# A change to a kernel

A Trainium2 kernel in raw Bass. Each change is traced through the code before it is run; then its result is given, and at the end why.

## The inputs

From the reference program:

~~~python
kernel_name = 'mk_hybrid_d1_jaxref_r8_6378d1'
~~~

The reference program's inputs, by name, type and shape:

~~~text
L0_attn_a_x: float32 [2, 1024, 512]
L0_attn_a_bv_q: float32 [4, 128]
L0_attn_a_bv_k: float32 [4, 128]
L0_attn_a_bv_v: float32 [4, 128]
L0_attn_b_Wqkv: float32 [512, 544]
L0_attn_b_Wo: float32 [512, 512]
L0_ffn_weight: float32 [512, 512]
L0_ffn_bias: float32 [512]
L0_ffn_gate_w: float32 [8, 512]
L0_ffn_in_channel_scale: float32 [8, 512]
L0_ffn_out_channel_scale: float32 [8, 512]
~~~

## The kernel

This version passes the check below. Parts that the changes do not touch are left out, as marked.

~~~python
from contextlib import ExitStack
import numpy as np
import concourse.bass as bass
import concourse.mybir as mybir
F32 = mybir.dt.float32
F32R = mybir.dt.float32r
BF16 = mybir.dt.bfloat16
ALU = mybir.AluOpType
ACT = mybir.ActivationFunctionType
AX = mybir.AxisListType
B, T, D = 2, 1024, 512
P = 128
NT = T // P
KT = D // P
CH = 512
NC = T // CH
TPC = CH // P
HA = 4
HB, DH = 32, 16
HP = P // 2
G = HB // 2
GQ = 4
QR = 32
E = 8
EPS = 1e-5
NEG = -1e30
R_SLOPE, R_OFF, R_MAX = 3 * DH, 3 * DH + 2, 3 * DH + 4
R_VALUE = R_SLOPE
NFIX = HP - R_SLOPE
NQS = 3
RS = 64
NPAIR = 3
NPB = 6
WORK = 2 * HA * T + 4 * TPC * CH + KT * CH
NKST = sum(2 * P * (a + 1) for a in range(NT // 2))
LEAD = 4
RATE_PERIOD = 4
MAX_RATE = 3
MOVE_BEHIND = 4
FIRST = 0
TAIL_AT = 52
KEYS_AT = 3
GROUP_ORDER = ("exp", "max", "pv", "exp", "max")
LAG = 2
def plan():
    units, events, count = [], [], {"act": 0, "dve": 0}
    def unit(who, kind, *args):
        count[who] += 1
        units.append(dict(kind=kind, args=args, who=who, order=count[who], k=len(units), slot=len(units) % NPAIR))
        events.append(("unit", units[-1]))
    def step(kind, *args):
        events.append((kind,) + args)
    def norm(b, l, c, stats=TPC):
        for t in range(TPC * (c + 1) - stats, TPC * (c + 1)):
            step("stats", b, l, t)
        step("norm", b, l, c)
    def turn(b, l, c):
        for t in range(TPC * c, TPC * (c + 1), 2):
            unit("act", "turn", b, l, t)
    def outs(b, f, *tiles):
        for t in tiles:
            unit("dve", "out", b, f, t)
            if f == 1 and t % 2 == 1:
                step("store", b, t - 1)
    def head(b):
        norm(b, 0, 0)
        turn(b, 0, 0)
        step("qT", b, 0)
    def sigs(b, m):
        for i in range(0, TPC * (m // HA + 1), 2):
            unit("act", "sig", b, m, i)
    def attn_a(b, first, last, *between):
        between = list(between)
        for m in range(first, last):
            c = m // HA
            for i in range(0, TPC * (c + 1), 2):
                unit("act", "sig", b, m, i)
                if between:
                    between.pop(0)()
            if m >= 1:
                step("weigh", b, m - 1)
    head(0)
    step("va", 0, 0)
    attn_a(0, 0, 1)
    norm(0, 0, 1)
    step("va", 0, 1)
    attn_a(0, 1, 2)
    unit("dve", "small", 0)
    step("channel_scales")
    step("sign")
    for b in range(B):
        if b == 0:
            attn_a(b, 2, 3)
            attn_a(b, 3, HA)
        else:
            step("weigh", b, 2)
            norm(b, 0, 1)
            step("va", b, 1)
        turn(b, 0, 1)
        step("qT", b, 1)
        if b == 0:
            unit("dve", "wT", 0, 0)
            unit("dve", "wT", 0, 1)
            step("halves")
        attn_a(b, HA, HA + 1)
        norm(b, 1, 0)
        attn_a(b, HA + 1, HA + 2)
        turn(b, 1, 0)
        unit("dve", "logits", b, 0, 0)
        attn_a(b, HA + 2, HA + 3, lambda: step("soft", b, 0, 0), lambda: unit("act", "rT", b, 0, 0),
               lambda: unit("dve", "ins", b, 0, 0, 0), lambda: unit("dve", "ins", b, 0, 0, 1))
        attn_a(b, HA + 3, NC * HA, *[lambda t=t: outs(b, 0, t) for t in range(TPC)])
        norm(b, 2, 0)
        step("weigh", b, NC * HA - 1)
        norm(b, 1, 1)
        turn(b, 2, 0)
        unit("dve", "q", b, 0, 0)
        turn(b, 1, 1)
        unit("dve", "logits", b, 0, 1)
        unit("dve", "q", b, 0, 1)
        step("soft", b, 0, 1)
        unit("act", "rT", b, 0, 1)
        unit("dve", "ins", b, 0, 1, 0)
        unit("dve", "ins", b, 0, 1, 1)
        unit("dve", "q", b, 0, 2)
        unit("dve", "q", b, 0, 3)
        step("stack", b, 0)
        step("stack", b, 1)
        outs(b, 0, *range(TPC, NT))
        norm(b, 2, 1)
        unit("act", "k", b, 0)
        unit("act", "v", b, 0)
        first, rest = softmax_events()
        def softmax(e):
            if e[0] == "unit":
                unit("act" if e[1] == "exp" else "dve", e[1], b, *e[2:])
                if e[1] == "mt" and e[2] == 1:
                    step("stack", b, 2)
                if e[1] == "mt" and e[2] == MOVE_BEHIND:
                    step("stack", b, 3)
            else:
                step(e[0], b, *e[1:])
        def some(n):
            for e in first[:n]:
                softmax(e)
            del first[:n]
        turn(b, 2, 1)
        for k in range(KT):
            unit("dve", "q", b, 1, k)
            some(FIRST)
        unit("act", "k", b, 1)
        some(FIRST)
        unit("act", "v", b, 1)
        some(len(first))
        tail = [lambda: norm(b, 3, 0), lambda: turn(b, 3, 0), lambda: unit("dve", "logits", b, 1, 0),
                lambda: step("soft", b, 1, 0), lambda: step("stats", b, 3, TPC),
                lambda: unit("act", "rT", b, 1, 0),
                lambda: unit("dve", "ins", b, 1, 0, 0), lambda: unit("dve", "ins", b, 1, 0, 1),
                lambda: outs(b, 1, 0), lambda: outs(b, 1, 1),
                lambda: step("stats", b, 3, TPC + 1), lambda: outs(b, 1, 2), lambda: outs(b, 1, 3)]
        if b + 1 < B:
            tail += [lambda: None, lambda: norm(b + 1, 0, 0), lambda: None,
                     lambda: turn(b + 1, 0, 0), lambda: step("qT", b + 1, 0)]
        group = 0
        for e in rest:
            softmax(e)
            if e[0] == "pv":
                group += 1
                if group > TAIL_AT and tail:
                    tail.pop(0)()
            if e == ("unit", "ot", NT - 1, 1) and b + 1 < B:
                assert not tail
                step("va", b + 1, 0)
                attn_a(b + 1, 0, 1)
        assert not tail
        norm(b, 3, 1, TPC - 2)
        if b + 1 < B:
            attn_a(b + 1, 1, 2)
        turn(b, 3, 1)
        unit("dve", "logits", b, 1, 1)
        step("soft", b, 1, 1)
        if b + 1 < B:
            sigs(b + 1, 2)
        unit("act", "rT", b, 1, 1)
        unit("dve", "ins", b, 1, 1, 0)
        unit("dve", "ins", b, 1, 1, 1)
        if b + 1 < B:
            step("weigh", b + 1, 1)
            sigs(b + 1, 3)
        outs(b, 1, *range(TPC, NT))
    return units, events
def softmax_events():
    groups = [(qt, half, kt) for qt in range(NT) for half in range(2) for kt in range(qt + 1)]
    extra = [[] for _ in groups]
    at, room_left = len(groups), 0
    first = []
    for qt in reversed(range(NT)):
        start = qt * (qt + 1) - LEAD
        if at > start:
            at, room_left = start, MAX_RATE
        us = [("mt", qt)] + [("max", qt, c, g) for c in reversed(range(qt // TPC + 1)) for g in reversed(range(G))]
        for u in us:
            if room_left == 0:
                at, room_left = at - 1, MAX_RATE - (at % RATE_PERIOD == 0)
            (extra[at] if at >= 0 else first).insert(0, ("unit",) + u)
            if u[0] == "max":
                room_left -= 1
    ev = []
    waiting = []
    for n, (qt, half, kt) in enumerate(groups):
        ahead = extra[n]
        waiting.append((qt, half, kt))
        exps = [("unit", "exp", qt, half, kt, gp) for gp in range(2)]
        for what in GROUP_ORDER:
            if what == "exp":
                ev.append(exps.pop(0))
            elif what == "max" and ahead:
                ev.append(ahead.pop(0))
            elif what == "pv" and len(waiting) > LAG:
                q2, h2, k2 = waiting.pop(0)
                ev.append(("pv", q2, h2, k2))
                ev += after(q2, h2, k2)
        ev += ahead
    for q2, h2, k2 in waiting:
        ev.append(("pv", q2, h2, k2))
        ev += after(q2, h2, k2)
    return first, put_off(ev)
def after(qt, half, kt):
    if kt < qt:
        return []
    return [("late", 1, ("unit", "ot", qt, half))] + ([("late", 2, ("unit", "tt", qt)), ("late", 3, ("unit", "wo", qt))] if half == 1 else [])
def put_off(ev):
    out, late = [], []
    for e in ev:
# ... lines 235 to 237 left out
        out.append(e)
        if e[0] == "pv":
            for x in late:
                x[0] -= 1
# ... lines 242 to 244 left out
def build(nc, x_in, bv_q, bv_k, bv_v, wqkv_in, wo_in, w_in, bias_in, gate_in, ics_in, ocs_in, cq_in, ramp_in, out):
    units, events = plan()
    with ExitStack() as ctx:
        def sb(name, shape, dt=F32):
            return ctx.enter_context(nc.sbuf_tensor(name, shape, dt))
        def psum(name, shape, dt=F32):
            return ctx.enter_context(nc.psum_tensor(name, shape, dt))
        def sem(name):
            return ctx.enter_context(nc.semaphore(name))
# ... lines 254 to 257 left out
        with nc.sbuf_tensor("xn", [P, NT, D], F32) as xn:
            pass
        qT_hi = sb("qT_hi", [P, NC, KT, CH], F32R)
        with nc.sbuf_tensor("work", [P, WORK], F32) as work:
            pass
        with nc.sbuf_tensor("before_early", [P, WORK - KT * CH], F32):
            with nc.sbuf_tensor("q_early", [P, KT, CH], F32R) as q_early:
# ... lines 265 to 268 left out
        with nc.sbuf_tensor("signs", [P, 2, KT, D], F32) as signs:
# ... lines 270 to 273 left out
        wk = sb("wk", [P, KT, 2, HP])
        wo = sb("wo", [P, KT, D])
        wT = sb("wT", [P, KT, D], F32R)
        narrow = sb("narrow", [P, T + 2 * D], F32R)
        rT = narrow[0:RS, 0:T]
        scales = narrow[0:RS, T:T + 2 * D].rearrange("r (a n) -> r a n", a=2)
        gateT = sb("gateT", [P, KT, E])
# ... lines 281 to 312 left out
        NQS_WORDS = G * 2 * P
        assert NQS_WORDS == HA * T == 2 * TPC * CH
        def area(at, *shape):
            n = int(np.prod(shape))
            names = "abcd"[:len(shape)]
            v = work[:, at:at + n]
            if len(shape) > 1:
                v = v.rearrange(f"p ({' '.join(names)}) -> p {' '.join(names)}", **dict(zip(names[1:], shape[1:])))
            return v
# ... lines 322 to 328 left out
        wraw, wsg = signs[:, 0, :, :], signs[:, 1, :, :]
        at = 2 * NQS_WORDS
        bv, hard, bsg, bdf, bnd = (area(at + 3 * P * i, 3, P)[0:HA] for i in range(5))
        at += 15 * P
        qks = area(at, P)[0:HA]
        sel = area(at + P, HA, P)[0:HA]
        at = 2 * NQS_WORDS + 2 * TPC * CH - 2 * D
        gate = area(at, D)[0:E]
        bias1 = area(at + D, D)[0:1]
        scale_raw = area(TPC * CH, 2, D)[0:RS]
        scale_lo = area(TPC * CH + 2 * D, 2, D)[0:RS]
# ... lines 340 to 343 left out
        otS = xnT[:, 0:2, CH:T]
        attT = xnT[:, 2, CH:T]
        att = xnT[:, 3, CH:T]
        pair = [psum(f"pair{i}", [P, 2, CH]) for i in range(NPAIR)]
        aux = [psum(f"aux{i}", [P, CH]) for i in range(2)]
# ... lines 349 to 365 left out
        filled = sem("filled")
        act_took = sem("act_took")
        dve_took = sem("dve_took")
# ... lines 369 to 396 left out
        pv_done = sem("pv_done")
        ot_ready = sem("ot_ready")
        rec_ready = sem("rec_ready")
        block = ctx.enter_context(nc.Block())
        def took_at(u):
            return took[u["who"]], u["order"]
        unit_of = {(u["kind"],) + u["args"]: u for u in units}
        def turned(b, l, t):
            return took_at(unit_of["turn", b, l, t - t % 2])
        def norm_T(l, c):
            return xnT_early if (l, c) == (1, 0) else xnT[:, :, c * CH:(c + 1) * CH]
        norm_order = {e[1:]: n for n, e in enumerate(e for e in events if e[0] == "norm")}
        stats_order = {e[1:]: n for n, e in enumerate(e for e in events if e[0] == "stats")}
        def normed(b, l, t):
            return norm_order[b, l, t // TPC] * TPC + t % TPC + 1
        def ffn_index(b, f, c):
            return (2 * b + f) * NC + c
        def tile_index(b, f, t):
            return (2 * b + f) * NT + t
        def last_max(b, qt):
            return unit_of["max", b, qt, qt // TPC, G - 1]
        def last_exp(b, qt):
            return unit_of["exp", b, qt, 1, qt, 1]
        exp_list = {b: [u for u in units if u["kind"] == "exp" and u["args"][0] == b] for b in range(B)}
        exp_index = {u["k"]: n for b in range(B) for n, u in enumerate(exp_list[b])}
        PV_PER = sum(2 * (q + 1) for q in range(NT))
        MASKS = TPC
        def pv_index(b, qt, half, kt):
            return b * PV_PER + qt * (qt + 1) + half * (qt + 1) + kt
        def diag_widths(c, i):
            return max(i * P - c * CH, 0)
        @block.sync
        def _(eng):
            xv = x_in.rearrange("b (t p) d -> b p t d", p=P)
            ov = out.rearrange("b (t p) d -> b p t d", p=P)
            def move_stack(b, a):
                if b == 0 and a == 0:
                    eng.wait_ge(cq_ready, 1)
                eng.wait_ge(*took_at(unit_of["q", b, a // 2, KT - 1]))
                if a >= NQS:
                    eng.wait_ge(filled, last_exp(b, 2 * (a - NQS) + 1)["k"] + 1)
                for j in range(2):
                    r = j * HP + R_SLOPE
                    for i in range(2):
                        at = (2 * i + j) * NFIX
                        eng.dma_start(qs_words[r:r + NFIX, a % NQS, :, i * P:(i + 1) * P],
                                      cq[at:at + NFIX, :, :].bitcast(F32)).then_inc(stack_moved[a], 16)
                lo = a % 2 * 2 * P
                for hh in range(8):
# ... lines 446 to 453 left out
            for e in events:
                if e[0] == "stack":
                    move_stack(*e[1:])
                elif e[0] == "store":
# ... lines 458 to 460 left out
                    if b + 1 < B:
                        eng.wait_ge(stored[t // 2], 16 * (b + 1))
                        eng.dma_start(x[:, t:t + 2, :], xv[b + 1, :, t:t + 2, :]).then_inc(x_loaded[t // 2], 16)
                elif e[0] == "unit" and e[1]["kind"] == "mt":
                    b, qt = e[1]["args"]
                    eng.wait_ge(*took_at(e[1]))
# ... lines 467 to 474 left out
        def _(eng):
# ... lines 476 to 498 left out
            def pad_weights():
                eng.wait_ge(big_loaded, 16 * 11)
                for j in range(2):
                    for part in range(3):
                        eng.tensor_copy(wk[:, :, j, part * DH:(part + 1) * DH], wqkv[:, :, HB * DH:HB * DH + DH]
                                        ).then_inc(pads_ready, 1)
                eng.tensor_copy(wk[:, :, 0, R_VALUE:HP], wqkv[:, :, HB * DH + DH:]).then_inc(pads_ready, 1)
            def after_norm(b, l, c):
                n = norm_order[b, l, c]
                mine = slice(TPC * c, TPC * (c + 1))
                eng.wait_ge(ln_var, n + 1)
                eng.tensor_tensor(rstd[:, mine], ve[:, mine], neghalf[:, mine], ALU.pow).then_inc(ln_rstd, 1)
                for t in range(TPC):
                    tile = TPC * c + t
                    if l in (1, 3):
                        eng.wait_ge(bias_copied, 1)
                        eng.wait_ge(xn_ready, normed(b, l, tile))
                        eng.tensor_tensor(x[:, tile, :], x[:, tile, :], bias_bc[:, :], ALU.add).then_inc(biased, 1)
            def stage_a_values(b, c):
                eng.wait_ge(setup_out, 2)
                if b > 0 and c == 0:
                    eng.wait_ge(pv_done, b * PV_PER)
                for t in range(TPC * c, TPC * (c + 1)):
                    eng.wait_ge(xn_ready, normed(b, 0, t))
                    eng.tensor_tensor(va[:, t, :], xn[:, t, :], vbc[:, :], ALU.mult).then_inc(va_ready, 1)
            def mask(u):
                b, m, i0 = u["args"]
                c = m // HA
                for i in (i0, i0 + 1):
                    if i >= TPC * c:
                        w = diag_widths(c, i)
                        blk = aw[m % 2][:, i, w:w + P]
                        eng.wait_ge(*took_at(u))
                        eng.affine_select(out=blk, in_=blk, compare_op=ALU.is_ge, fill=0.0, base=0,
                                          pattern=[[1, P]], channel_multiplier=-1).then_inc(aw_masked, 1)
            def stack_keys(b, c):
                eng.wait_ge(keys_step, 5 * (b * NC + c + 1))
                eng.wait_ge(biased, NT * (2 * b + 1))
                for a in (2 * c, 2 * c + 1):
                    n_k = 2 * P * (a + 1)
                    for j in range(2):
                        r = j * HP
                        eng.tensor_tensor(kst[a][r:r + HP, j, :], keys[r:r + HP, 0:n_k], ramp[r:r + HP, T - n_k:T],
                                          ALU.add).then_inc(kst_ready, 1)
                eng.wait_ge(kst_ready, b * NT + (c + 1) * NT // 2)
            for e in events:
# ... lines 545 to 550 left out
                elif e[0] == "halves":
                    eng.wait_ge(*took_at(unit_of["wT", 0, 1]))
                    eng.wait_ge(aw_masked, MASKS * HA)
                    eng.memset(kst_all[HP:P, 0, :].bitcast(F32), 0.0).then_inc(halves_zeroed, 1)
                    eng.wait_ge(halves_zeroed, 1)
                    eng.memset(kst_all[0:HP, 1, :].bitcast(F32), 0.0).then_inc(halves_zeroed, 1)
                    eng.wait_ge(halves_zeroed, 2)
                elif e[0] == "unit" and e[1]["kind"] == "sig":
                    mask(e[1])
                elif e[0] == "unit" and e[1]["kind"] == "k":
                    stack_keys(*e[1]["args"])
        @block.scalar
        def _(eng):
# ... lines 564 to 572 left out
            eng.dma_start(cq_raw, cq_in).then_inc(cq_loaded, 16)
            eng.dma_start(wraw, w_in.rearrange("(o p) h -> p o h", p=P)).then_inc(w_in_sem, 16)
            for kt in range(KT):
                for half in range(2):
                    w = wqkv[:, kt, 0:HB * DH].rearrange("p (m h n) -> p m h n", m=KT, h=2)
                    eng.dma_start(w[:, :, half, :],
                                  wqkv_in[kt * P:(kt + 1) * P, half * D // 2:(half + 1) * D // 2]
                                  .rearrange("p (m n) -> p m n", m=KT)).then_inc(big_loaded, 16)
            eng.dma_start(wqkv[:, :, HB * DH:], wqkv_in.rearrange("(k p) n -> p k n", p=P)[:, :, HB * DH:]
                          ).then_inc(big_loaded, 16)
            eng.dma_start(wo[:, :, :], wo_in.rearrange("(k p) n -> p k n", p=P)).then_inc(big_loaded, 16)
            eng.dma_start(ramp[:, :], ramp_in).then_inc(big_loaded, 16)
            for e in events:
                if e[0] == "sign":
                    eng.wait_ge(w_in_sem, 16)
                    eng.activation(wsg, wraw, ACT.Sign).then_inc(sign_ready, 1)
                if e[0] == "soft":
                    _, b, f, c = e
                    mine = slice(TPC * c, TPC * (c + 1))
                    eng.wait_ge(*took_at(unit_of["logits", b, f, c]))
                    eng.activation(lexp[:, mine, :], lsub[:, mine, :], ACT.Exp).then_inc(exp_ready, 1)
                if e[0] != "unit":
                    continue
                u = e[1]
                kind, args, bank = u["kind"], u["args"], pair[u["slot"]]
                if kind in ("turn", "sig", "rT", "out", "q", "k", "v", "exp"):
                    eng.wait_ge(filled, u["k"] + 1)
                if kind == "turn":
                    _, l, t = args
                    at = t % TPC * P
                    eng.activation(norm_T(l, t // TPC)[:, :, at:at + 2 * P], bank[:, :, :].rearrange("p a (b q) -> p (a b) q", b=2),
                                   ACT.Copy).then_inc(act_took, 1)
                elif kind == "sig":
                    b, m, i = args
                    c = m // HA
                    if m >= 2 and i == 0:
                        eng.wait_ge(av_done, b * HA * NC + m - 1)
                    if i + 1 < TPC * c:
                        eng.activation(aw[m % 2][:, i:i + 2, :], bank[:, :, :], ACT.Sigmoid).then_inc(act_took, 1)
                    else:
                        w0, w1 = diag_widths(c, i), diag_widths(c, i + 1)
                        eng.activation(aw[m % 2][:, i, w0:CH], bank[:, 0, w0:CH], ACT.Sigmoid)
                        eng.activation(aw[m % 2][:, i + 1, w1:CH], bank[:, 1, w1:CH], ACT.Sigmoid).then_inc(act_took, 1)
                elif kind == "rT":
                    c = args[2]
                    eng.activation(rT[:, c * CH:(c + 1) * CH], bank[0:RS, 0, :], ACT.Copy).then_inc(act_took, 1)
                elif kind == "ins":
                    b, f, c, kp = args
                    eng.wait_ge(*took_at(u))
                    if c >= 1 and kp == 0:
                        eng.wait_ge(filled, unit_of["out", b, f, TPC * c - 1]["k"] + 1)
                    eng.activation(h_hi[:, 2 * kp:2 * kp + 2, :], hf[c][:, kp, :, :], ACT.Copy).then_inc(hi_ready, 1)
                elif kind == "out":
                    b, f, t = args
                    if t % TPC >= 2:
                        eng.wait_ge(xf_added, tile_index(b, f, t - 2) + 1)
                    eng.activation(osb[f][t // TPC][:, t % 2, :], bank[:, 1, :], ACT.Copy).then_inc(os_ready, 1)
                elif kind == "q":
                    b, c, k = args
                    eng.activation(qT_hi[:, c, k, :], bank[:, 0, :], ACT.Copy).then_inc(qT_split, 1)
                elif kind == "k":
                    b, c = args
                    if c > 0:
                        eng.wait_ge(filled, unit_of["v", b, c - 1]["k"] + 1)
                        eng.wait_ge(keys_step, 5 * (b * NC + c - 1) + 1)
                    eng.activation(kv, bank[:, 0, :], ACT.Copy).then_inc(act_took, 1)
                elif kind == "v":
                    b, c = args
                    eng.activation(vb[:, TPC * c:TPC * (c + 1), 0:DH],
                                   bank[:, 0, :].rearrange("p (t d) -> p t d", d=P)[:, :, R_VALUE:R_VALUE + DH],
                                   ACT.Copy).then_inc(act_took, 1)
                elif kind == "exp":
                    b, n = args[0], exp_index[u["k"]]
                    if n == KEYS_AT:
                        eng.wait_ge(kst_ready, (b + 1) * NT)
                    if n in (NPB - 2, NPB - 1):
                        eng.wait_ge(stack_moved[0], 16 * 28 * (b + 1))
                        eng.wait_ge(stack_moved[1], 16 * 28 * (b + 1))
                    if n >= NPB:
                        _, qt, half, kt, _ = exp_list[b][n - NPB]["args"]
                        eng.wait_ge(pv_done, pv_index(b, qt, half, kt) + 1)
                    eng.activation(pb[:, n % NPB, :, :], bank[:, :, :], ACT.Exp).then_inc(act_took, 1)
        @block.tensor
        def _(eng):
            def room(u):
                if u["k"] >= NPAIR:
                    eng.wait_ge(*took_at(units[u["k"] - NPAIR]))
            eng.wait_ge(const_ready, 11)
            eng.wait_ge(bind_step, 7)
            eng.transpose(aux[0][:, 0:HA], qks[:, :], ident[0:HA, 0:HA]).then_inc(setup_pe, 1)
            for h in range(HA):
                mm = eng.matmul(aux[1][:, h * P:(h + 1) * P], sel[:, h, :], bnd[:, 2, :], start=True, stop=True)
            mm.then_inc(setup_pe, 1)
            def weigh(b, m):
                c, h = divmod(m, HA)
                n = b * HA * NC + m
                eng.wait_ge(*took_at(unit_of["sig", b, m, TPC * (c + 1) - 2]))
                eng.wait_ge(aw_masked, MASKS * (n + 1))
                eng.wait_ge(va_ready, NT * b + TPC * (c + 1))
                if m >= 2:
                    eng.wait_ge(xa_added, n - 1)
                elif b > 0:
                    eng.wait_ge(ot_ready, 2 * NT * b)
                for t in range(TPC * c, TPC * c + TPC):
                    lo = (t - TPC * c) * P
                    for i in range(t + 1):
                        mm = eng.matmul(aux[n % 2][:, lo:lo + P], aw[m % 2][:, i, lo:lo + P],
                                        va[:, i, h * P:(h + 1) * P], start=(i == 0), stop=(i == t))
                mm.then_inc(av_done, 1)
            def pv(b, qt, half, kt):
                if kt == 0 and qt * 2 + half >= 2:
                    eng.wait_ge(ot_ready, (b * NT + qt) * 2 + half - 1)
                for gp in range(2):
                    u = unit_of["exp", b, qt, half, kt, gp]
                    eng.wait_ge(*took_at(u))
                    for i in range(2):
                        j = 2 * gp + i
                        mm = eng.matmul(aux[half][j * QR:(j + 1) * QR, :], vb[:, kt, :],
                                        pb[:, exp_index[u["k"]] % NPB, i, :], start=(kt == 0), stop=(kt == qt),
                                        tile_position=(0, j * QR))
                mm.then_inc(pv_done, 1)
            for e in events:
                if e[0] == "weigh":
                    weigh(*e[1:])
                if e[0] == "pv":
                    pv(*e[1:])
                if e[0] != "unit":
                    continue
# ... lines 701 to 703 left out
                room(u)
                if kind == "small":
                    eng.wait_ge(small_loaded, 32)
                    eng.matmul(bank[:, 0, :], ones1[:, :], bias1[:, :], start=True, stop=True)
                    for kt in range(KT):
                        mm = eng.transpose(bank[:, 1, kt * E:(kt + 1) * E], gate[:, kt * P:(kt + 1) * P],
                                           ident[0:E, 0:E])
                elif kind == "wT":
                    _, kp = args
                    eng.wait_ge(sign_ready, 1)
                    for kt in (2 * kp, 2 * kp + 1):
                        for o in range(KT):
                            mm = eng.transpose(bank[:, kt % 2, o * P:(o + 1) * P], wsg[:, o, kt * P:(kt + 1) * P],
                                               ident[:, :])
                elif kind == "turn":
                    _, l, t0 = args
                    for t in (t0, t0 + 1):
                        eng.wait_ge(xn_ready, normed(b, l, t))
                        for kt in range(KT):
                            at = (kt % 2 * 2 + t - t0) * P
                            mm = eng.transpose(bank[:, kt // 2, at:at + P], xn[:, t, kt * P:(kt + 1) * P], ident[:, :])
                elif kind == "sig":
                    _, m, i0 = args
                    c, h = divmod(m, HA)
                    eng.wait_ge(qT_ready, (b * NC + c) * HA + h + 1)
                    for i in (i0, i0 + 1):
                        w = diag_widths(c, i)
                        mm = eng.matmul(bank[:, i - i0, w:CH], xnT[:, h, i * P:(i + 1) * P],
                                        qT[:, h, c * CH + w:(c + 1) * CH], start=True, stop=True)
                elif kind == "logits":
                    _, f, c = args
                    for t in range(TPC):
                        tile = TPC * c + t
                        eng.wait_ge(*turned(b, 2 * f + 1, tile))
                        for kt in range(KT):
                            mm = eng.matmul(bank[:, 0, t * E:(t + 1) * E], norm_T(2 * f + 1, c)[:, kt, t * P:(t + 1) * P],
                                            gateT[:, kt, :], start=(kt == 0), stop=(kt == KT - 1))
                elif kind == "rT":
                    _, f, c = args
                    eng.wait_ge(soft_step, 6 * ffn_index(b, f, c) + 6)
                    for t in range(TPC):
                        mm = eng.transpose(bank[0:RS, 0, t * P:(t + 1) * P], rstk[:, TPC * c + t, :], ident[:, :])
                elif kind == "ins":
                    _, f, c, kp = args
                    eng.wait_ge(*took_at(unit_of["rT", b, f, c]))
                    for i in range(2):
                        k = 2 * kp + i
                        mm = eng.matmul(bank[:, i, :], scales[:, 0, k * P:(k + 1) * P], rT[:, c * CH:(c + 1) * CH],
                                        start=True, stop=True)
                elif kind == "out":
                    _, f, t = args
                    eng.wait_ge(lo_ready, 2 * ffn_index(b, f, t // TPC) + 2)
                    eng.matmul(bank[:, 1, :], rT[:, t * P:(t + 1) * P], scales[:, 1, :], start=True, stop=True)
                    parts = [(h, kt) for h in (h_hi, h_lo) for kt in range(KT)]
                    for m, (h, kt) in enumerate(parts):
                        mm = eng.matmul(bank[:, 0, :], h[:, kt, t % TPC * P:(t % TPC + 1) * P], wT[:, kt, :],
                                        start=(m == 0), stop=(m == len(parts) - 1))
                elif kind == "q":
# ... lines 762 to 772 left out
                elif kind == "v":
                    _, c = args
                    eng.wait_ge(*took_at(unit_of["k", b, c]))
                    for t in range(TPC):
                        mm = eng.transpose(bank[:, 0, t * P:(t + 1) * P], kv[:, t * P:(t + 1) * P], ident[:, :])
                elif kind == "max":
                    _, qt, c, g = args
                    w = min(CH, (qt + 1) * P - c * CH)
# ... lines 781 to 790 left out
                elif kind == "mt":
# ... lines 792 to 796 left out
                    mm = eng.transpose(bank[0:HB, 0, 0:P], nmx[:, qt % 2, :], ident[:, :])
                elif kind == "exp":
                    _, qt, half, kt, gp = args
                    g = (2 * half + gp) * GQ
                    eng.wait_ge(max_moved[qt % 2], 16 * 4 * ((b * NT + qt) // 2 + 1))
                    eng.wait_ge(*took_at(unit_of["v", b, NC - 1]))
                    for i in range(2):
                        mm = eng.matmul(bank[:, i, :], kst[qt // 2][:, i, kt * P:(kt + 1) * P],
                                        qs[:, qt // 2 % NQS, g:g + GQ, qt % 2 * P:(qt % 2 + 1) * P],
                                        start=True, stop=kt < qt)
                    if kt == qt:
                        for i in range(2):
                            mm = eng.matmul(bank[:, i, :], identb[:, :],
                                            negtriT[:, :].unsqueeze(1).to_broadcast([P, GQ, P]),
                                            start=False, stop=True)
                elif kind == "ot":
                    _, qt, half = args
                    eng.wait_ge(ot_ready, (b * NT + qt) * 2 + half + 1)
                    for g in range(GQ):
                        mm = eng.transpose(bank[:, 0, g * P:(g + 1) * P], otS[:, half, g * P:(g + 1) * P], ident[:, :])
                elif kind == "tt":
                    _, qt = args
                    eng.wait_ge(*took_at(unit_of["ot", b, qt, 1]))
                    for kt in range(KT):
                        mm = eng.transpose(bank[:, 0, kt * P:(kt + 1) * P], att[:, kt * P:(kt + 1) * P], ident[:, :])
                elif kind == "wo":
                    _, qt = args
                    eng.wait_ge(*took_at(unit_of["tt", b, qt]))
                    for kt in range(KT):
                        mm = eng.matmul(bank[:, 0, :], attT[:, kt * P:(kt + 1) * P], wo[:, kt, :],
                                        start=(kt == 0), stop=(kt == KT - 1))
                mm.then_inc(filled, 1)
        @block.vector
        def _(eng):
# ... lines 831 to 846 left out
            eng.wait_ge(setup_pe, 1)
            eng.tensor_copy(wqk[:, :], aux[0][:, 0:HA]).then_inc(setup_out, 1)
            eng.wait_ge(setup_pe, 2)
            eng.tensor_copy(vbc[:, :], aux[1][:, :]).then_inc(setup_out, 1)
            eng.wait_ge(const_ready, 11)
            eng.tensor_reduce(key_scale[:, 1:2], ident[:, R_VALUE:HP], AX.X, ALU.add).then_inc(key_scale_step, 1)
# ... lines 853 to 855 left out
            def channel_scales():
                eng.wait_ge(scales_loaded, 128)
                eng.tensor_copy(scales[:, :, :], scale_raw).then_inc(scales_step, 1)
                eng.wait_ge(cq_loaded, 16)
                eng.tensor_copy(cq[:, :, :], cq_raw).then_inc(cq_ready, 1)
                eng.wait_ge(scales_step, 1)
                eng.tensor_tensor(scale_lo[QR:RS], scale_raw[QR:RS], scales[QR:RS, :, :].bitcast(F32), ALU.subtract
                                  ).then_inc(scales_step, 1)
                eng.wait_ge(scales_step, 2)
                eng.tensor_copy(scales[QR:RS, :, :], scale_lo[QR:RS]).then_inc(scales_step, 1)
            def tile_ready(b, l, t):
                if l == 0:
                    eng.wait_ge(x_loaded[t // 2], 16 * (b + 1))
                elif l == 1:
                    eng.wait_ge(xa_added, b * HA * NC + HA * (t // TPC + 1))
                elif l == 2:
                    eng.wait_ge(xf_added, tile_index(b, 0, t) + 1)
                else:
                    eng.wait_ge(*took_at(unit_of["wo", b, t]))
            def norm(b, l, c):
                n = norm_order[b, l, c]
                tiles = range(TPC * c, TPC * (c + 1))
                mine = slice(TPC * c, TPC * (c + 1))
                for t in tiles:
                    eng.wait_ge(ln_stats, stats_order[b, l, t] + 1)
                    eng.bn_aggr(mv[:, t, :], st[:, t, :]).then_inc(ln_aggr, 1)
                eng.wait_ge(ln_aggr, (n + 1) * TPC)
                eng.tensor_scalar(ve[:, mine], mv[:, mine, 1], EPS, None, ALU.add).then_inc(ln_var, 1)
                if l == 3:
                    for a in (2 * c, 2 * c + 1):
                        eng.wait_ge(stack_moved[a], 16 * 28 * (b + 1))
                eng.wait_ge(ln_rstd, n + 1)
                for t in tiles:
                    eng.tensor_scalar(xn[:, t, :], x[:, t, :], mv[:, t, 0:1], rstd[:, t:t + 1],
                                      ALU.subtract, ALU.mult).then_inc(xn_ready, 1)
            def route(b, f, c):
                n = ffn_index(b, f, c)
                mine = slice(TPC * c, TPC * (c + 1))
                eng.wait_ge(exp_ready, n + 1)
                eng.tensor_reduce(lsum[:, mine], lexp[:, mine, :], AX.X, ALU.add).then_inc(soft_step, 1)
                eng.wait_ge(soft_step, 6 * n + 2)
                eng.reciprocal(lrec[:, mine], lsum[:, mine]).then_inc(soft_step, 1)
                eng.wait_ge(soft_step, 6 * n + 3)
                eng.tensor_tensor(rt[:, mine, :], lexp[:, mine, :],
                                  lrec[:, mine].unsqueeze(2).to_broadcast([P, TPC, E]), ALU.mult).then_inc(soft_step, 1)
                eng.wait_ge(soft_step, 6 * n + 4)
                eng.tensor_copy(rt_hi[:, mine, :], rt[:, mine, :]).then_inc(rt_split, 1)
                eng.wait_ge(rt_split, n + 1)
                places = rstk[:, mine, :].rearrange("p t (a e) -> p t a e", a=2)
                both = [P, TPC, 2, E]
                hi = rt_hi[:, mine, :].bitcast(F32).unsqueeze(2).to_broadcast(both)
                eng.tensor_copy(places[:, :, :, 0:E], hi).then_inc(soft_step, 1)
                eng.tensor_tensor(places[:, :, :, E:2 * E], rt[:, mine, :].unsqueeze(2).to_broadcast(both), hi,
                                  ALU.subtract).then_inc(soft_step, 1)
            for e in events:
# ... lines 911 to 913 left out
                    _, b, l, t = e
                    tile_ready(b, l, t)
                    eng.bn_stats(st[:, t, :], x[:, t, :]).then_inc(ln_stats, 1)
                elif e[0] == "norm":
                    norm(*e[1:])
                elif e[0] == "qT":
                    _, b, c = e
                    eng.wait_ge(*turned(b, 0, TPC * c + TPC - 1))
                    for h in range(HA):
                        eng.tensor_scalar(qT[:, h, c * CH:(c + 1) * CH], xnT[:, h, c * CH:(c + 1) * CH],
                                          wqk[:, h:h + 1], None, ALU.mult).then_inc(qT_ready, 1)
                elif e[0] == "weigh":
                    _, b, m = e
                    c, h = divmod(m, HA)
                    n = b * HA * NC + m
                    xs = x[:, TPC * c:TPC * c + TPC, h * P:(h + 1) * P]
                    eng.wait_ge(av_done, n + 1)
                    eng.tensor_tensor(xs, aux[n % 2][:, :].rearrange("p (t q) -> p t q", q=P), xs, ALU.add
                                      ).then_inc(xa_added, 1)
                elif e[0] == "soft":
                    route(*e[1:])
                elif e[0] == "pv":
                    _, b, qt, half, kt = e
                    if kt == qt:
                        eng.wait_ge(pv_done, pv_index(b, qt, half, kt) + 1)
                        if qt > 0:
                            eng.wait_ge(filled, unit_of["ot", b, qt - 1, half]["k"] + 1)
                        eng.tensor_copy(otS[:, half, :], aux[half][:, :]).then_inc(ot_ready, 1)
                if e[0] != "unit":
                    continue
                u = e[1]
                kind, args, bank = u["kind"], u["args"], pair[u["slot"]]
                b = args[0]
                if kind in ("small", "wT", "logits", "ins", "max", "mt", "ot", "tt", "wo"):
                    eng.wait_ge(filled, u["k"] + 1)
                if kind == "small":
                    eng.tensor_copy(bias_bc[:, :], bank[:, 0, :]).then_inc(bias_copied, 1)
                    eng.tensor_copy(gateT[:, :, :], bank[:, 1, 0:KT * E].rearrange("p (k e) -> p k e", e=E)
                                    ).then_inc(dve_took, 1)
                elif kind == "wT":
                    _, kp = args
                    eng.tensor_copy(wT[:, 2 * kp:2 * kp + 2, :], bank[:, :, :]).then_inc(dve_took, 1)
                elif kind == "logits":
                    _, f, c = args
                    mine = slice(TPC * c, TPC * (c + 1))
                    lg = bank[:, 0, 0:TPC * E].rearrange("p (t e) -> p t e", e=E)
                    eng.tensor_reduce(lmax[:, mine], lg, AX.X, ALU.max).then_inc(soft_step, 1)
                    eng.wait_ge(soft_step, 6 * ffn_index(b, f, c) + 1)
                    eng.tensor_tensor(lsub[:, mine, :], lg, lmax[:, mine].unsqueeze(2).to_broadcast([P, TPC, E]),
                                      ALU.subtract).then_inc(dve_took, 1)
                elif kind == "ins":
                    _, f, c, kp = args
                    if f == 1 and c == 0 and kp == 0:
                        for a in range(NT // 2):
                            eng.wait_ge(stack_moved[a], 16 * 28 * (b + 1))
                    eng.tensor_tensor(hf[c][:, kp, :, :], bank[:, :, :],
                                      norm_T(2 * f + 1, c)[:, 2 * kp:2 * kp + 2, :], ALU.mult).then_inc(dve_took, 1)
                    eng.wait_ge(hi_ready, 2 * ffn_index(b, f, c) + kp + 1)
                    eng.tensor_tensor(h_lo[:, 2 * kp:2 * kp + 2, :], hf[c][:, kp, :, :],
                                      h_hi[:, 2 * kp:2 * kp + 2, :].bitcast(F32), ALU.subtract).then_inc(lo_ready, 1)
                elif kind == "out":
# ... lines 975 to 977 left out
                    eng.wait_ge(os_ready, n + 1)
                    eng.tensor_tensor(o, bank[:, 0, :], o, ALU.mult).then_inc(dve_took, 1)
                    eng.wait_ge(*took_at(u))
                    eng.wait_ge(biased, n + 1)
                    eng.tensor_tensor(x[:, t, :], o, x[:, t, :], ALU.add).then_inc(xf_added, 1)
                elif kind == "q":
                    _, c, k = args
                    eng.wait_ge(qT_split, (b * NC + c) * KT + k + 1)
                    eng.tensor_tensor(qT_lo[c][:, k, :], bank[:, 0, :], qT_hi[:, c, k, :].bitcast(F32), ALU.subtract
                                      ).then_inc(dve_took, 1)
                elif kind == "k":
                    _, c = args
# ... lines 990 to 994 left out
                    for n, r in enumerate((QR, HP + QR)):
                        eng.tensor_copy(kst[-1][r:r + DH, n, cols], keys[r:r + DH, cols]).then_inc(keys_step, 1)
                        eng.wait_ge(keys_step, 5 * (b * NC + c) + 2 * n + 2)
                        eng.tensor_tensor(keys[r:r + DH, cols], keys[r:r + DH, cols],
                                          kst[-1][r:r + DH, n, cols].bitcast(F32), ALU.subtract).then_inc(keys_step, 1)
                elif kind == "max":
                    _, qt, c, g = args
                    w = min(CH, (qt + 1) * P - c * CH)
                    o = mx[:, qt % 2, c, :] if qt >= TPC else nmx[:, qt % 2, :]
                    if 2 <= qt < TPC and g == 0:
                        eng.wait_ge(filled, unit_of["mt", b, qt - 2]["k"] + 1)
                    o = o.rearrange("p (j g) -> p j g", j=2)[:, :, g]
                    eng.tensor_reduce(o, bank[:, :, 0:w], AX.X, ALU.max, negate=True).then_inc(dve_took, 1)
                    if c == qt // TPC and g == G - 1 and qt >= TPC:
                        eng.wait_ge(*took_at(u))
                        eng.wait_ge(filled, unit_of["mt", b, qt - 2]["k"] + 1)
                        eng.tensor_tensor(nmx[:, qt % 2, :], mx[:, qt % 2, 0, :], mx[:, qt % 2, 1, :], ALU.min
                                          ).then_inc(max_ready, 1)
                elif kind == "mt":
                    _, qt = args
                    if qt >= 2 or b > 0:
                        eng.wait_ge(max_moved[qt % 2], 16 * 4 * ((b * NT + qt) // 2))
                    eng.tensor_copy(mT_hi[:, qt % 2, :], bank[0:HB, 0, 0:P]).then_inc(max_split, 1)
                    eng.wait_ge(max_split, b * NT + qt + 1)
                    eng.tensor_tensor(mT_lo[:, qt % 2, :], bank[0:HB, 0, 0:P], mT_hi[:, qt % 2, :].bitcast(F32),
                                      ALU.subtract).then_inc(dve_took, 1)
                elif kind == "ot":
                    _, qt, half = args
                    o = bank[:, 0, :].rearrange("p (h d) -> p h d", d=QR)
                    eng.reciprocal(rec[:, half, :].unsqueeze(2), o[:, :, DH:DH + 1]).then_inc(rec_ready, 1)
                    eng.wait_ge(rec_ready, (b * NT + qt) * 2 + half + 1)
                    if qt > 0 and half == 0:
                        eng.wait_ge(filled, unit_of["tt", b, qt - 1]["k"] + 1)
                    eng.tensor_tensor(att[:, half * D // 2:(half + 1) * D // 2].rearrange("p (h d) -> p h d", d=DH),
                                      o[:, :, 0:DH], rec[:, half, :].unsqueeze(2).to_broadcast([P, HB // 2, DH]),
                                      ALU.mult).then_inc(dve_took, 1)
                elif kind == "tt":
                    _, qt = args
                    if qt > 0:
                        eng.wait_ge(filled, unit_of["wo", b, qt - 1]["k"] + 1)
                    eng.tensor_copy(attT[:, :], bank[:, 0, :]).then_inc(dve_took, 1)
                elif kind == "wo":
                    _, qt = args
                    eng.tensor_tensor(x[:, qt, :], bank[:, 0, :], x[:, qt, :], ALU.add).then_inc(dve_took, 1)
def split12(v):
    hi = (((v.view(np.uint32) + np.uint32(0x800)) >> np.uint32(12)) << np.uint32(12)).view(np.float32)
    return hi, v - hi
def constants():
    base = 2.0 ** (-2.0 ** (-(np.log2(HB) - 3)))
    slope = (base ** np.arange(1, HB + 1, dtype=np.float64)).astype(np.float32)
    cq = np.zeros((2, 2, NFIX, G, P), np.float32)
    ramp = np.zeros((P, T), np.float32)
    for j in range(2):
        for g in range(G):
            half, gp, g4 = g // 8, g // 4 % 2, g % 4
            s = slope[16 * half + 4 * g4 + 2 * gp + j]
            for a in range(2):
                cq[a, j, 0, g, :], cq[a, j, 1, g, :] = split12(np.full(P, s, np.float32))
                off = (-s.astype(np.float64) * (a * P + np.arange(P))).astype(np.float32)
                cq[a, j, 2, g, :], cq[a, j, 3, g, :] = split12(off)
        ramp[j * HP + R_SLOPE:j * HP + R_OFF, :] = np.arange(T) - (T - 2 * P)
        ramp[j * HP + R_OFF:j * HP + R_MAX + 2, :] = 1.0
    cq = cq.reshape(4 * NFIX, G, P)
    return cq, ramp
_INS = ["L0_attn_a_x", "L0_attn_a_bv_q", "L0_attn_a_bv_k", "L0_attn_a_bv_v", "L0_attn_b_Wqkv", "L0_attn_b_Wo",
        "L0_ffn_weight", "L0_ffn_bias", "L0_ffn_gate_w", "L0_ffn_in_channel_scale", "L0_ffn_out_channel_scale"]
def kernel(**inputs):
    import concourse.bacc as _bacc
    from concourse.bass_utils import run_bass_kernel_spmd as _run
    nc = _bacc.Bacc("TRN2", target_bir_lowering=False, num_devices=1)
    arrays = {f"in_{n}_dram": np.ascontiguousarray(inputs[n]) for n in _INS}
    cq, ramp = constants()
    arrays["slope_rows_dram"], arrays["position_rows_dram"] = cq, ramp
    args = [nc.dram_tensor(n, a.shape, mybir.dt.from_np(a.dtype), kind="ExternalInput").ap() for n, a in arrays.items()]
    out = nc.dram_tensor("out_0_dram", (B, T, D), F32, kind="ExternalOutput").ap()
    build(nc, *args, out)
    r = _run(nc, [arrays], core_ids=[0])
    return r.results[0]["out_0_dram"]
~~~

## The check

Each version is built for the chip and then run in the instruction-level simulator with its race detector on. The run must end, and the outputs must be finite and agree with the reference within bounds. A version can fail by a data race, a semaphore race, a deadlock, NaN or inf, wrong values, a read of memory that it has not written, or a refusal by the build. The simulator fills memory that was never written with NaN and refuses most reads of bytes that still belong to an earlier tile.

## Change 1, to the kernel above

~~~diff
--- before.py
+++ after.py
@@ -34,11 +34,11 @@
 WORK = 2 * HA * T + 4 * TPC * CH + KT * CH
 NKST = sum(2 * P * (a + 1) for a in range(NT // 2))
 LEAD = 4
-RATE_PERIOD = 4
 MAX_RATE = 3
+THIRD_BEHIND = 1
 MOVE_BEHIND = 4
 FIRST = 0
-TAIL_AT = 52
+TAIL_AT = 51
 KEYS_AT = 3
 GROUP_ORDER = ("exp", "max", "pv", "exp", "max")
 LAG = 2
@@ -133,8 +133,8 @@
         first, rest = softmax_events()
         def softmax(e):
             if e[0] == "unit":
-                unit("act" if e[1] == "exp" else "dve", e[1], b, *e[2:])
-                if e[1] == "mt" and e[2] == 1:
+                unit("act" if e[1] in ("exp", "tt") else "dve", e[1], b, *e[2:])
+                if e[1] == "mt" and e[2] == THIRD_BEHIND:
                     step("stack", b, 2)
                 if e[1] == "mt" and e[2] == MOVE_BEHIND:
                     step("stack", b, 3)
@@ -151,6 +151,8 @@
         unit("act", "k", b, 1)
         some(FIRST)
         unit("act", "v", b, 1)
+        if THIRD_BEHIND < 0:
+            step("stack", b, 2)
         some(len(first))
         tail = [lambda: norm(b, 3, 0), lambda: turn(b, 3, 0), lambda: unit("dve", "logits", b, 1, 0),
                 lambda: step("soft", b, 1, 0), lambda: step("stats", b, 3, TPC),
@@ -201,7 +203,7 @@
         us = [("mt", qt)] + [("max", qt, c, g) for c in reversed(range(qt // TPC + 1)) for g in reversed(range(G))]
         for u in us:
             if room_left == 0:
-                at, room_left = at - 1, MAX_RATE - (at % RATE_PERIOD == 0)
+                at, room_left = at - 1, MAX_RATE
             (extra[at] if at >= 0 else first).insert(0, ("unit",) + u)
             if u[0] == "max":
                 room_left -= 1
@@ -591,11 +593,18 @@
                     mine = slice(TPC * c, TPC * (c + 1))
                     eng.wait_ge(*took_at(unit_of["logits", b, f, c]))
                     eng.activation(lexp[:, mine, :], lsub[:, mine, :], ACT.Exp).then_inc(exp_ready, 1)
+                if e[0] == "pv":
+                    _, b, qt, half, kt = e
+                    if kt == qt:
+                        eng.wait_ge(pv_done, pv_index(b, qt, half, kt) + 1)
+                        if qt > 0:
+                            eng.wait_ge(filled, unit_of["ot", b, qt - 1, half]["k"] + 1)
+                        eng.activation(otS[:, half, :], aux[half][:, :], ACT.Copy).then_inc(ot_ready, 1)
                 if e[0] != "unit":
                     continue
                 u = e[1]
                 kind, args, bank = u["kind"], u["args"], pair[u["slot"]]
-                if kind in ("turn", "sig", "rT", "out", "q", "k", "v", "exp"):
+                if kind in ("turn", "sig", "rT", "out", "q", "k", "v", "exp", "tt"):
                     eng.wait_ge(filled, u["k"] + 1)
                 if kind == "turn":
                     _, l, t = args
@@ -641,6 +650,11 @@
                     eng.activation(vb[:, TPC * c:TPC * (c + 1), 0:DH],
                                    bank[:, 0, :].rearrange("p (t d) -> p t d", d=P)[:, :, R_VALUE:R_VALUE + DH],
                                    ACT.Copy).then_inc(act_took, 1)
+                elif kind == "tt":
+                    b, qt = args
+                    if qt > 0:
+                        eng.wait_ge(filled, unit_of["wo", b, qt - 1]["k"] + 1)
+                    eng.activation(attT, bank[:, 0, :], ACT.Copy).then_inc(dve_took, 1)
                 elif kind == "exp":
                     b, n = args[0], exp_index[u["k"]]
                     if n == KEYS_AT:
@@ -932,19 +946,12 @@
                                       ).then_inc(xa_added, 1)
                 elif e[0] == "soft":
                     route(*e[1:])
-                elif e[0] == "pv":
-                    _, b, qt, half, kt = e
-                    if kt == qt:
-                        eng.wait_ge(pv_done, pv_index(b, qt, half, kt) + 1)
-                        if qt > 0:
-                            eng.wait_ge(filled, unit_of["ot", b, qt - 1, half]["k"] + 1)
-                        eng.tensor_copy(otS[:, half, :], aux[half][:, :]).then_inc(ot_ready, 1)
                 if e[0] != "unit":
                     continue
                 u = e[1]
                 kind, args, bank = u["kind"], u["args"], pair[u["slot"]]
                 b = args[0]
-                if kind in ("small", "wT", "logits", "ins", "max", "mt", "ot", "tt", "wo"):
+                if kind in ("small", "wT", "logits", "ins", "max", "mt", "ot", "wo"):
                     eng.wait_ge(filled, u["k"] + 1)
                 if kind == "small":
                     eng.tensor_copy(bias_bc[:, :], bank[:, 0, :]).then_inc(bias_copied, 1)
@@ -1028,11 +1035,6 @@
                     eng.tensor_tensor(att[:, half * D // 2:(half + 1) * D // 2].rearrange("p (h d) -> p h d", d=DH),
                                       o[:, :, 0:DH], rec[:, half, :].unsqueeze(2).to_broadcast([P, HB // 2, DH]),
                                       ALU.mult).then_inc(dve_took, 1)
-                elif kind == "tt":
-                    _, qt = args
-                    if qt > 0:
-                        eng.wait_ge(filled, unit_of["wo", b, qt - 1]["k"] + 1)
-                    eng.tensor_copy(attT[:, :], bank[:, 0, :]).then_inc(dve_took, 1)
                 elif kind == "wo":
                     _, qt = args
                     eng.tensor_tensor(x[:, qt, :], bank[:, 0, :], x[:, qt, :], ALU.add).then_inc(dve_took, 1)
~~~

### Trace

1. The diff, hunk by hunk.
 - Constants: `RATE_PERIOD` goes, `THIRD_BEHIND = 1` comes, `TAIL_AT` 52 to 51.
 - `softmax`: `tt` units become `"act"`; the stack 2 trigger is named.
 - `if THIRD_BEHIND < 0` step added.
 - `softmax_events`: `room_left` is always 3.
 - Scalar: gains the `pv` copy of `aux[half]` into `otS`, incrementing `ot_ready`.
 - Scalar: `"tt"` joins the `filled` wait list.
 - Scalar: gains the `tt` copy of `bank[:, 0, :]` into `attT`, incrementing `dve_took`.
 - Vector: the `pv` branch, the `tt` list entry and the `tt` branch are removed.

2. Constants. `THIRD_BEHIND` is 1, so `e[2] == THIRD_BEHIND` is the old test and the `< 0` branch is dead. For `TAIL_AT`, there are 2·(1+…+8) = 72 `pv` events, so pops occur for group 52 to 72, which is 21 chances. The tail holds 13 entries, or 18 for b = 0. The later assert at `("unit", "ot", NT - 1, 1)` follows the last `pv`, or comes at the end of `put_off`, whose lines are partly left out. Starting one group earlier can only empty the tail sooner. Closed.

3. Max pacing. Does three per group break an order? Insertion runs backwards with `insert(0, ...)`, so list order is kept. The qt = 4 list starts at group 4·5−4 = 16 and takes 32 maxes at 3 each, groups 16 down to 6. qt = 3 would start at 8, but `at` is already about 6, so it continues from there to about 1, and the earlier ones go on down, ending in `first`. Both engines read the same list. Groups 6 to 16 thus carry about three maxes, emitted as `exp, max, pv, exp, max, max`. The pacing alone harms nothing.

4. The `otS` copy on Scalar. Operands: `aux[half]` is PSUM, fp32, 512 columns, and the destination is SBUF. The Trainium skill lets ScalarE read PSUM and write SBUF. The waits moved with it: `pv_done` at `pv_index + 1`, and `filled` for the previous `ot`. Can the copy block an exp that the `pv` needs? At group n the `pv` of group n−2 is emitted, whose exps are earlier in Scalar's program, so PE can finish. `ot_ready` keeps a single incrementing engine, now ACT, in the order 1, 2, 3…; PE's `ot` waits `(b*NT+qt)*2+half+1`, and `pv` and `weigh` (partly unseen events aside) use the same counts. Sound.

5. The `tt` operands. `attT` is `xnT[:, 2, CH:T]`, 512 columns, and `bank[:, 0, :]` is 512. The `filled` wait for the unit exists through the list, and the wait for `wo` of qt−1 moved along. PE's `wo` waits `took_at(tt)`. Legal for the engine.

6. The count for `tt`. `unit("act" …)` does `count["act"] += 1`, and `took_at(u)` returns `took[u["who"]], u["order"]`. The `took` table is in the left-out lines; by its use, `"act"` goes with `act_took` and `"dve"` with `dve_took`, as every printed act branch does `.then_inc(act_took, 1)` or hands the bank to a dve consumer under another semaphore. The new line does `eng.activation(attT, bank[:, 0, :], ACT.Copy).then_inc(dve_took, 1)`. So is the increment on the counter that its waiters read? It is not: waiters of `tt` look at `act_took`, and ACT raises `dve_took`. (`out`, `q` and `ins` are declared dve and raised by Vector, so they agree.)

7. The first consequence, on `dve_took`. qt = 0 has groups 0 and 1. Group 1's `pv` (half 1) comes at n = 3, with `tt` two `pv` later, at n = 5. There the events are about: exp (k−2), max (k−1), pv, `tt` (k), exp (k+1), max (k+2). Let max k−1 have dve order v. Before it `dve_took` ends at v−1. Vector's reduce of k−1 brings v. ACT's `tt` waits only `filled >= k+1` and its own queue; nothing orders it against Vector's reduce of k−1, since PE fills k without that reduce (room for k waits on k−3). So ACT's increment can bring the counter to v while Vector is still reading the bank.

8. Who waits on v? `room` for unit k+2 waits `took_at(units[k-1])`, that is `dve_took >= v`. It can be met by Vector's reduce or by ACT's copy, which are unordered. Does another wait close it? PE has only `room`, then the max unit's own waits (partly left out, on stacks and keys), none shown to be on the Vector read of k−1. If ACT's increment arrives first, PE overwrites slot (k−1) % 3 under the reduce. That bank access is a consequence; the wait itself is already ambiguous. From there `dve_took` runs one ahead, so later dve waits in this stretch are similarly early. `max` with qt ≥ 4 also uses `eng.wait_ge(*took_at(u))` before the `nmx` minimum, which then no longer shows that its own reduce is complete.

9. The second consequence, on `act_took`. After `tt` of qt = 0 with order w, the earlier acts give w−1. Unit k+3 waits `act_took >= w`: exp k+1 supplies it, so PE goes on with a deficit of one. `pv` lags two groups and gets through as well.

10. The second `tt`. Group 5's `pv` is at n = 7, so `tt` of qt = 1 is at about n = 9: `tt` (k), exp (k+1), max, max (k+3). Its order is w'. Acts before it total w'−1, less the lost one: w'−2. Exp k+1 brings w'−1. Unit k+3 waits for w', and PE, being in order, can fill no further act unit before that. PE stops, and Scalar and Vector wait on `filled` for ever. So the deadlock is also there, a few groups after step 8's wait.

11. Removed waits on Vector. Vector's `ot` still waits `filled`, which implies `ot_ready` through PE. Vector's `wo` waits `filled`, after PE's `wo`. Nothing else leaned on the removed block.

12. Weighing. The one fault is the wrong semaphore on the `tt` copy. It gives two unordered engines raising `dve_took`, with a wait met by either, from the first `tt` on (group 5 of batch 0); a possible overwrite of a bank under Vector; and a certain stall at the second `tt`, near group 9. The ambiguous wait is reached before the stall, and the race detector is on, so a semaphore race is expected first, with deadlock the next most likely report.

Verdict before the run: it fails with a semaphore race (chance of passing: 2 in 100).

### Result

The version failed with a semaphore race.

~~~text
SemaphoreRace: Activation (I-991) increments semaphore 125:dve_took from 93 to 94 and is not ordered after PE (I-3503)'s wait for it >= 93, which can be met by DVE (I-10093) (incremented it to 93) and also by this update: on hardware the wait may pass after either.
~~~

## Why change 1 failed

Another version passed the same check. Against the failing version:

~~~diff
--- before.py
+++ after.py
@@ -38,7 +38,7 @@
 THIRD_BEHIND = 1
 MOVE_BEHIND = 4
 FIRST = 0
-TAIL_AT = 51
+TAIL_AT = 52
 KEYS_AT = 3
 GROUP_ORDER = ("exp", "max", "pv", "exp", "max")
 LAG = 2
@@ -654,7 +654,7 @@
                     b, qt = args
                     if qt > 0:
                         eng.wait_ge(filled, unit_of["wo", b, qt - 1]["k"] + 1)
-                    eng.activation(attT, bank[:, 0, :], ACT.Copy).then_inc(dve_took, 1)
+                    eng.activation(attT, bank[:, 0, :], ACT.Copy).then_inc(act_took, 1)
                 elif kind == "exp":
                     b, n = args[0], exp_index[u["k"]]
                     if n == KEYS_AT:
~~~

Change 1 moves the `tt` unit to Scalar: `unit("act" if e[1] in ("exp", "tt") else "dve", ...)` gives it an order in the act count. The new copy still raises the other counter: `eng.activation(attT, bank[:, 0, :], ACT.Copy).then_inc(dve_took, 1)`.

`dve_took` then has two raisers, Vector and Activation. PE's `room` waits `took_at(units[u["k"] - NPAIR])` before it refills a bank. The message shows such a wait for `dve_took` at 93 or more: DVE (I-10093) brought 93, and Activation's I-991 brought 94. Nothing orders I-991 after DVE's increment or after PE's wait, so Activation's increment can be the one that meets 93 while Vector still reads its bank. That I-991 is the `tt` copy is likely; it is the only Activation instruction in the printed code that raises `dve_took`.

The rule, that where every increment adds 1, one which a `wait_ge` does not count must be ordered after the wait or after the increments that the wait counts, fits the message. The repair's `then_inc(act_took, 1)` cures it: each counter again has one raising engine and matches the planned order.

A chip would be harmed too. By the code, PE may overwrite a bank that Vector is reading, which the Trainium skill's PSUM page calls a collision with wrong data. `act_took` also stays one short after each `tt`, so a later act wait is never met (not run).

The trace in hindsight. The forecast was right. Steps 6 to 8 decided it: the `tt` unit is counted as act but raises `dve_took`, and PE's wait can be met by either engine. The message names that semaphore, those two engines and PE's wait.

Step 9 is false where it lets PE go on with a deficit of one. In the same group, unit k+4 waits for exp k+1, of order w+1, while `act_took` stands at w and the next act unit comes later in PE's order. By the code PE would therefore stop in the first `tt`'s group, and not at the second `tt` as steps 10 and 12 have it; the ambiguous wait at unit k+2 still comes before that. Step 3 is slightly off: the qt = 5 list ends in group 16 and leaves room there for one max, so the qt = 4 list ends in group 5, not 6. Neither slip touches steps 6 to 8. Step 6 rested on the left-out `took` table, and the message's `dve_took` fits its reading. Steps 7, 9 and 10 place units by group partly through left-out `put_off`; the deadlock they forecast was not run, and the passing version lacks it.

To carry over. When a unit of work moves to another engine and its planned counter changes with it, check that the moved instruction's `then_inc` names the same semaphore that `took_at` makes its waiters read.
